# A change to a kernel

A Trainium2 kernel in Tile for eight cores. Each change is traced through the code before it is run; then its result is given, and at the end why.

## The inputs

From the reference program:

~~~python
kernel_name = 'mk_perceiver_d1_seqx_r4_9e3074'
~~~

The reference program's inputs, by name, type and shape, before any split over the cores:

~~~text
x: bfloat16 [4, 256, 256]
ctx_512: bfloat16 [4, 4096, 128]
L0_xattn_Wq: bfloat16 [256, 256]
L0_xattn_Wkv: bfloat16 [512, 128]
L0_xattn_Wo: bfloat16 [256, 256]
L0_attn_in_proj_w: bfloat16 [1024, 256]
L0_attn_conv_w: bfloat16 [512, 1, 4]
L0_attn_conv_b: bfloat16 [512]
L0_attn_x_proj_w: bfloat16 [48, 512]
L0_attn_dt_proj_w: bfloat16 [512, 16]
L0_attn_dt_proj_b: bfloat16 [512]
L0_attn_A_log: bfloat16 [512, 16]
L0_attn_D: bfloat16 [512]
L0_attn_out_proj_w: bfloat16 [256, 512]
L0_ffn_w_gate: bfloat16 [1024, 256]
L0_ffn_w_up: bfloat16 [1024, 256]
L0_ffn_w_down: bfloat16 [256, 1024]
~~~

## The kernel

This version passes the check below.

~~~python
from contextlib import ExitStack
import concourse.bass as bass
from concourse import mybir
from concourse.replica_groups import get_hbm_peer
AF = mybir.ActivationFunctionType
OP = mybir.AluOpType
AX = mybir.AxisListType
BF = mybir.dt.bfloat16
F32 = mybir.dt.float32
MAGIC = 12582912.0
EPS = 1e-5
PAIR = ("core_a", "core_b")
def input_shard_spec():
    return {
        "x": (PAIR, None, None),
        "ctx_512": (PAIR, None, None),
        "L0_xattn_Wq": ("hbm", None),
    }
def kernel(tc, ins, outs):
    with ExitStack() as es:
        _kernel(tc, ins, outs, es)
def _kernel(tc, ins, outs, es):
    nc = tc.nc
    V, S, G, PE = nc.vector, nc.scalar, nc.gpsimd, nc.tensor
    out = outs[0]
    CH = [128, 128]
    NCH = len(CH)
    OFF = [sum(CH[:c]) for c in range(NCH)]
    const = es.enter_context(tc.sbuf_pool(name="const", bufs=1))
    work = es.enter_context(tc.sbuf_pool(name="work", bufs=2))
    pacc = es.enter_context(tc.psum_pool(name="pacc", bufs=1))
    pm = es.enter_context(tc.psum_pool(name="pm", bufs=2))
    pw = es.enter_context(tc.psum_pool(name="pw", bufs=1))
    def ct(shape, dt, name):
        return const.tile(shape, dt, name=name)
    def ps(shape, dt=F32):
        return pm.tile(shape, dt, name="m", tag="m")
    def psw(shape, dt=F32):
        return pw.tile(shape, dt, name="w", tag="w")
    orecv = [ct([128, 2, CH[c]], BF, f"orecv{c}") for c in range(NCH)]
    precv = [ct([128, 256], BF, f"precv{c}") for c in range(NCH)]
    gath = [ct([CH[c] // 2, 8, 256], BF, f"gath{c}") for c in range(NCH)]
    fw = ct([128, 8, 768], BF, "fw")
    wgat = ct([128, 8, 4], F32, "wgat")
    cc = es.enter_context(
        tc.collective(
            replica_groups=[list(range(8))],
            shared_outs=[t[:] for t in orecv + precv + gath + [fw, wgat]],
            sems=3 * NCH + 2,
        )
    )
    x_sb = ct([128, 2, 256], BF, "x_sb")
    ctx_sb = ct([128, 32, 128], BF, "ctx_sb")
    wq_sb = ct([128, 256], BF, "wq_sb")
    wkv_sb = ct([128, 2, 128], BF, "wkv_sb")
    ctx_v = ins["ctx_512"][:, :, :].rearrange("b (p j) l -> p (b j) l", p=128)
    xv = ins["x"][:, :, :].rearrange("b (i p) d -> p (b i) d", p=128)
    nc.sync.dma_start(out=x_sb[:], in_=xv)
    nc.scalar.dma_start(out=ctx_sb[:, 0:4], in_=ctx_v[:, 0:4])
    nc.scalar.dma_start(out=wq_sb[:], in_=ins["L0_xattn_Wq"][:, :])
    spid = nc.sync.partition_id()
    hh = spid % 2
    ho = 1 - hh
    for w in range(2):
        nc.sync.dma_start(out=wkv_sb[:, w], in_=ins["L0_xattn_Wkv"][bass.ds(hh * 128 + 256 * w, 128), :])
    nc.sync.dma_start(out=ctx_sb[:, 4:12], in_=ctx_v[:, 4:12])
    nc.sync.dma_start(out=ctx_sb[:, 12:20], in_=ctx_v[:, 12:20])
    nc.sync.dma_start(out=ctx_sb[:, 20:32], in_=ctx_v[:, 20:32])
    S.preload_act_table_set("natural_log_exp_and_others")
    vpid = nc.vector.partition_id() % 2
    wo_sb = ct([128, 2, 2, 128], BF, "wo_sb")
    wip_sb = ct([128, 6, 256], BF, "wip_sb")
    cw_sb = ct([128, 4, 4], BF, "cw_sb")
    cbrow = ct([128, 512], BF, "cbrow")
    V.memset(cbrow[:], 0.0)
    xpw_sb = ct([48, 512], BF, "xpw_sb")
    dtw_sb = ct([128, 2, 16], BF, "dtw_sb")
    dtbrow = ct([128, 256], BF, "dtbrow")
    V.memset(dtbrow[:], 0.0)
    alog_sb = ct([128, 2, 16], BF, "alog_sb")
    dvec = ct([128, 2], BF, "dvec")
    wout_sb = ct([128, 2, 256], BF, "wout_sb")
    wsl = ct([128, 3, 256], BF, "wsl")
    wo = ins["L0_xattn_Wo"][:, :].rearrange("(k p) h -> p k h", p=128)
    ipw = ins["L0_attn_in_proj_w"]
    cw = ins["L0_attn_conv_w"]
    cb = ins["L0_attn_conv_b"]
    xpw = ins["L0_attn_x_proj_w"]
    for q, h in ((0, hh), (1, ho)):
        nc.sync.dma_start(
            out=wip_sb[:, 2 * q : 2 * q + 2, :],
            in_=ipw[bass.ds(h * 256, 256), :].rearrange("(k p) d -> p k d", p=128),
        )
        nc.sync.dma_start(
            out=cw_sb[:, 2 * q : 2 * q + 2, :],
            in_=cw[bass.ds(h * 256, 256), :, :].rearrange("(k p) o j -> p k (o j)", p=128),
        )
        nc.sync.dma_start(out=wo_sb[:, :, q, :], in_=wo[:, :, bass.ds(h * 128, 128)])
        nc.sync.dma_start(out=cbrow[0:1, q * 256 : q * 256 + 256], in_=cb[None, bass.ds(h * 256, 256)])
        nc.sync.dma_start(out=xpw_sb[:, q * 256 : q * 256 + 256], in_=xpw[:, bass.ds(h * 256, 256)])
    nc.sync.dma_start(
        out=wip_sb[:, 4:6, :], in_=ipw[bass.ds(hh * 256 + 512, 256), :].rearrange("(k p) d -> p k d", p=128)
    )
    nc.sync.dma_start(
        out=dtw_sb[:], in_=ins["L0_attn_dt_proj_w"][bass.ds(hh * 256, 256), :].rearrange("(k p) r -> p k r", p=128)
    )
    nc.sync.dma_start(out=dtbrow[0:1, :], in_=ins["L0_attn_dt_proj_b"][None, bass.ds(hh * 256, 256)])
    nc.sync.dma_start(
        out=alog_sb[:], in_=ins["L0_attn_A_log"][bass.ds(hh * 256, 256), :].rearrange("(k p) r -> p k r", p=128)
    )
    nc.sync.dma_start(
        out=dvec[:], in_=ins["L0_attn_D"][bass.ds(hh * 256, 256)].rearrange("(k p) -> p k", p=128)
    )
    nc.sync.dma_start(
        out=wout_sb[:],
        in_=ins["L0_attn_out_proj_w"][:, bass.ds(hh * 256, 256)].rearrange("(k p) e -> p k e", p=128),
    )
    fww = [ins["L0_ffn_w_gate"], ins["L0_ffn_w_up"], ins["L0_ffn_w_down"]]
    for i in range(2):
        nc.sync.dma_start(out=wsl[:, i], in_=fww[i][bass.ds(spid * 128, 128), :])
    nc.sync.dma_start(out=wsl[:, 2].rearrange("p (k i) -> p k i", k=2),
                      in_=fww[2][:, bass.ds(spid * 128, 128)].rearrange("(k p) i -> p k i", p=128))
    ident = ct([128, 128], BF, "ident")
    V.memset(ident[:], 0.0)
    G.affine_select(out=ident[:], in_=ident[:], compare_op=OP.not_equal, fill=1.0, base=0,
                    pattern=[[-1, 128]], channel_multiplier=1)
    m8 = ct([128, 8], F32, "m8")
    qmask = ct([128, 4], F32, "qmask")
    V.memset(m8[:], 1.0)
    G.affine_select(out=m8[:], in_=m8[:], compare_op=OP.is_ge, fill=0.0, base=0,
                    pattern=[[-16, 8]], channel_multiplier=1)
    G.affine_select(out=m8[:], in_=m8[:], compare_op=OP.is_ge, fill=0.0, base=15,
                    pattern=[[16, 8]], channel_multiplier=-1)
    blk1 = ct([128, 8], BF, "blk1")
    vaug = ct([128, 32, 8, 32], BF, "vaug")
    lastG = None
    for j in range(0, 32, 4):
        lastG = G.memset(vaug[:, j : j + 4, :, 16:32], 1.0)
    def transpose_to(dst, srcs, copy_eng=None, pool=None):
        n = len(srcs)
        p = srcs[0].shape[0]
        f = srcs[0].shape[1]
        t = (pool or ps)([128, n, p], BF)
        for k, s in enumerate(srcs):
            PE.transpose(t[:f, k, :], s, ident[:p, :p])
        if copy_eng is S:
            S.copy(dst, t[:f])
        else:
            V.tensor_copy(dst, t[:f])
    st = ct([128, 2, 6], F32, "st")
    mv = ct([128, 2, 2], F32, "mv")
    lv = ct([128, 2], F32, "lv")
    rs = ct([128, 2], F32, "rs")
    xn0 = ct([128, 2, 256], BF, "xn0")
    xcent = ct([128, 2, 256], BF, "xcent")
    wqT = ct([128, 2, 128], BF, "wqT")
    wkvT = ct([128, 2, 128], BF, "wkvT")
    x0T = ct([128, 2, 256], BF, "x0T")
    qbd = [ct([128, 4, CH[c]], BF, f"qbd{c}") for c in range(NCH)]
    def norm_x(i):
        V.tensor_scalar(xn0[:, i], x_sb[:, i], mv[:, i, 0:1], rs[:, i : i + 1], OP.subtract, OP.mult)
    def ln_x(i, norm=True):
        V.bn_stats(out=st[:, i], in_=x_sb[:, i])
        V.bn_aggr(out=mv[:, i], in_=st[:, i])
        S.activation(lv[:, i : i + 1], mv[:, i, 1:2], AF.Ln, bias=EPS)
        S.activation(rs[:, i : i + 1], lv[:, i : i + 1], AF.Exp, scale=-0.5)
        if norm:
            norm_x(i)
    def q_tr(i):
        transpose_to(x0T[:, :, i * 128 : i * 128 + 128], [xn0[:, i, 0:128], xn0[:, i, 128:256]])
    def q_mm(i):
        qps = ps([128, 128])
        for k in range(2):
            PE.matmul(qps[:], lhsT=wqT[:, k], rhs=x0T[:, k, i * 128 : i * 128 + 128], start=(k == 0), stop=(k == 1))
        last = None
        for c in range(NCH):
            if OFF[c] // 128 != i:
                continue
            o = OFF[c] % 128
            for g in range(4):
                src, m = qps[:, o : o + CH[c]], qmask[:, g : g + 1]
                if g >= 2 and i == 0:
                    S.mul(qbd[c][:, g], src, m)
                else:
                    last = V.tensor_scalar(qbd[c][:, g], src, m, None, OP.mult)
        return last
    kT = ct([128, 32, 128], BF, "kT")
    ksq = ctx_sb[:].rearrange("p (g a) b -> p g (a b)", a=4)
    cTs = {}
    hooks = {}
    def kv_tr(g, eng=None):
        cT = work.tile([128, 4, 128], BF, name="cT")
        transpose_to(cT[:], [ctx_sb[:, j] for j in range(4 * g, 4 * g + 4)], eng)
        cTs[g] = cT
    def k_mm(g, split=False):
        cT = cTs[g]
        kp = ps([128, 4, 128])
        PE.matmul(kp[:].rearrange("p a b -> p (a b)"), lhsT=wkvT[:, 0], rhs=cT[:].rearrange("p a b -> p (a b)"),
                  start=True, stop=True)
        if split:
            S.copy(kT[:, 4 * g : 4 * g + 2], kp[:, 0:2])
            V.tensor_copy(kT[:, 4 * g + 2 : 4 * g + 4], kp[:, 2:4])
        else:
            V.tensor_copy(kT[:, 4 * g : 4 * g + 4], kp[:])
    def k_sq(g):
        k = kT[:, 4 * g : 4 * g + 4].rearrange("p a b -> p (a b)")
        hooks["sq"] = (G if g < 7 else V).tensor_tensor(ksq[:, g], k, k, OP.mult)
        hooks["sq%d" % g] = hooks["sq"]
    def v_mm(g):
        cT = cTs.pop(g)
        vp = ps([128, 4, 128])
        for j in range(4):
            PE.matmul(vp[:, j], lhsT=cT[:, j], rhs=wkvT[:, 1], start=True, stop=True)
        hooks.setdefault("v" if g else "v0", None)
        r = V.tensor_copy(vaug[:, 4 * g : 4 * g + 4, :, 0:16], vp[:].rearrange("p j (h d) -> p j h d", d=16))
        if hooks["v" if g else "v0"] is None:
            hooks["v" if g else "v0"] = r
    def spin(dst, n, w=512, behind=None):
        for _ in range(n):
            m = PE.matmul(dst[:, 0:w], lhsT=warm[:, 0:128], rhs=warm[:, 0:w], start=True, stop=True)
            if behind is not None:
                queue_behind(m, behind)
    with tc.manual_schedule(engines={mybir.EngineType.PE, mybir.EngineType.Activation, mybir.EngineType.DVE}):
        warm = ct([128, 512], BF, "warm")
        V.memset(warm[:], 0.0)
        wps = ps([128, 512])
        spin(wps, 6)
        ln_x(0)
        kv_tr(0)
        transpose_to(wqT[:], [wq_sb[:, 0:128], wq_sb[:, 128:256]], S)
        V.tensor_tensor(qmask[:], m8[:, 0:4], m8[:, 4:8], OP.add)
        spin(wps, 1, 256)
        q_tr(0)
        transpose_to(wkvT[:], [wkv_sb[:, 0], wkv_sb[:, 1]], S)
        q_mm(0)
        spin(wps, 1, 256)
        k_mm(0, True)
        spin(wps, 1, 512)
    def queue_behind(ins, first):
        tc.add_manual_dep(ins.ins, first.ins.name,
                          mybir.DependencyInfo(mybir.DependencyClass.NoSync, mybir.DependencyReason.DATA))
    accs = [None] * NCH
    def attention(c, pS):
        T = CH[c]
        nk = 128 // T
        ns = 32 // nk
        acc = pacc.tile([128, 2, T], F32, name="acc", tag="acc")
        accs[c] = acc
        ptile = {}
        def scores(i):
            s = pS.tile([128, 2, nk, 4 * T], F32, name="s", tag="s")
            for kk in range(nk):
                for rg in range(2):
                    r = slice(64 * rg, 64 * rg + 64)
                    PE.matmul(s[:, rg, kk], lhsT=kT[r, i * nk + kk], rhs=qbd[c][r].rearrange("p g t -> p (g t)"),
                              start=True, stop=True)
            p = work.tile([128, 2, nk, 4, T], BF, name="p", tag="p", bufs=4)
            e = S.activation(p[:].rearrange("p a k g t -> p a (k g t)"), s[:].rearrange("p a k f -> p a (k f)"),
                             AF.Exp, scale=0.25)
            if i == 3:
                hooks.setdefault("s", e)
            ptile[i] = p
        def pv(i):
            p = ptile.pop(i)
            for kk in range(nk):
                j = i * nk + kk
                for rg in range(2):
                    for g in range(4):
                        hooks["pv"] = PE.matmul(acc[32 * g : 32 * g + 32, rg], lhsT=vaug[:, j, 4 * rg + g], rhs=p[:, rg, kk, g],
                                  start=(j == 0 and rg == 0), stop=(j == 31), tile_position=(0, 32 * g),
                                  skip_group_check=True)
        for i in range(0, ns + 2, 2):
            for d in range(2):
                if i + d < ns:
                    scores(i + d)
            yield
            for d in range(2):
                if i >= 2:
                    pv(i - 2 + d)
            yield
    LIMIT = (4.0 * 42.0) ** 2
    flags = []
    def score_flag():
        G.tensor_copy(blk1[:], m8[:])
        qs = []
        for c in range(NCH):
            t = ct([128, 512], BF, f"qsq{c}")
            q = qbd[c][:].rearrange("p g t -> p (g t)")
            V.tensor_tensor(t[:], q, q, OP.mult)
            qs.append(t)
        for t in qs[1:]:
            V.tensor_tensor(qs[0][:], qs[0][:], t[:], OP.max)
        qm = ct([128, 2], BF, "qm")
        def head_max(t, i):
            p = ps([128, 32])
            for j in range(4):
                PE.matmul(p[:, 8 * j : 8 * j + 8], lhsT=t[:, 128 * j : 128 * j + 128], rhs=blk1[:],
                          start=(j == 0), stop=(j == 3), skip_group_check=True)
            V.tensor_reduce(qm[:, i : i + 1], p[:], AX.X, OP.max)
        V.tensor_tensor(ksq[:, 0:2], ksq[:, 0:2], ksq[:, 2:4], OP.max)
        yield
        head_max(qs[0][:], 0)
        V.tensor_tensor(ksq[:, 0:2], ksq[:, 0:2], ksq[:, 4:6], OP.max)
        V.tensor_tensor(ksq[:, 0], ksq[:, 0], ksq[:, 1], OP.max)
        yield
        k_sq(7)
        V.tensor_tensor(ksq[:, 0], ksq[:, 0], ksq[:, 6], OP.max)
        V.tensor_tensor(ksq[:, 0], ksq[:, 0], ksq[:, 7], OP.max)
        yield
        head_max(ksq[:, 0], 1)
        yield
        p = ps([1, 2, 128])
        for i in range(2):
            PE.matmul(p[:, i], lhsT=qm[:, i : i + 1], rhs=ident[:], start=(i == 0), stop=(i == 1), skip_group_check=True)
        top = ct([1, 2], F32, "top")
        V.tensor_reduce(top[:], p[:], AX.X, OP.max)
        yield
        flag = ct([1, 1], mybir.dt.int32, "flag")
        V.tensor_scalar(flag[:], top[:, 0:1], top[:, 1:2], LIMIT, OP.mult, OP.is_gt)
        flags.append(nc.values_load(
            flag[0:1, 0:1], min_val=0, max_val=1))
        yield
    def safe_attention(c):
        T = CH[c]
        acc = accs[c]
        ones = work.tile([128, 128], BF, name="gone", bufs=1)
        V.memset(ones[:], 1.0)
        mx = work.tile([128, 8], F32, name="gmax", bufs=1)
        V.memset(mx[:], -3.0e38)
        bm = work.tile([128, 8], F32, name="gbm", bufs=1)
        qz = work.tile([128, 2, 4, T], BF, name="qz", bufs=1)
        V.memset(qz[:], 0.0)
        for rg in range(2):
            r = slice(64 * rg, 64 * rg + 64)
            V.tensor_copy(qz[r, rg], qbd[c][r])
        with tc.For_i(0, 8) as b:
            for h in range(8):
                s = ps([T, 512])
                PE.matmul(s[:], lhsT=qz[:, h // 4, h % 4], rhs=kT[:, bass.ds(b * 4, 4)].rearrange("p a b -> p (a b)"),
                          start=True, stop=True)
                V.tensor_reduce(bm[0:T, h : h + 1], s[:], AX.X, OP.max)
            V.tensor_tensor(mx[0:T], mx[0:T], bm[0:T], OP.max)
        V.tensor_scalar(mx[0:T], mx[0:T], -1.0, None, OP.mult)
        dm = work.tile([128, 8, T], BF, name="dm", bufs=1)
        for h in range(8):
            V.tensor_scalar(dm[0:T, h], ident[0:T, 0:T], mx[0:T, h : h + 1], None, OP.mult)
        PE.matmul(acc[:].rearrange("p a t -> p (a t)"), lhsT=warm[:, 0:128], rhs=warm[:, 0 : 2 * T],
                  start=True, stop=False, skip_group_check=True)
        with tc.For_i(0, 32) as j:
            vj = work.tile([128, 8, 32], BF, name="vj", bufs=1)
            V.tensor_copy(vj[:], vaug[:, bass.ds(j, 1)].rearrange("p a h e -> p (a h) e"))
            for rg in range(2):
                s = ps([128, 4 * T])
                PE.matmul(s[:], lhsT=ones[0:T], rhs=dm[0:T, 4 * rg : 4 * rg + 4].rearrange("p h t -> p (h t)"),
                          start=True, stop=False)
                PE.matmul(s[:], lhsT=kT[:, bass.ds(j, 1)].rearrange("p a b -> p (a b)"),
                          rhs=qz[:, rg].rearrange("p g t -> p (g t)"), start=False, stop=True)
                e = work.tile([128, 4, T], BF, name="sp")
                S.activation(e[:].rearrange("p g t -> p (g t)"), s[:], AF.Exp, scale=0.25)
                for g in range(4):
                    PE.matmul(acc[32 * g : 32 * g + 32, rg],
                              lhsT=vj[:, 4 * rg + g], rhs=e[:, g],
                              start=False, stop=False, tile_position=(0, 32 * g), skip_group_check=True)
    W = {}
    def prep_mamba():
        def tr(dst, srcs):
            transpose_to(dst, srcs, None, psw)
        anat = ct([128, 2, 16], F32, "anat")
        queue_behind(S.activation(anat[:], alog_sb[:], AF.Exp), hooks["s"])
        W["anat"] = anat
        o128 = ct([128, 128], BF, "o128")
        G.memset(o128[:], 1.0 / 256.0)
        W["o128"] = o128
        onesrow = ct([128, 128], BF, "onesrow")
        G.memset(onesrow[:], 1.0)
        W["onesrow"] = onesrow
        xnT = ct([128, 2, 4 + 256], BF, "xnT")
        G.memset(xnT[:, :, 0:4], 0.0)
        W["xnT"] = xnT
        hst = ct([128, 32], BF, "hst")
        G.memset(hst[:], 0.0)
        W["hst"] = hst
        W["selx"] = []
        for c in range(NCH):
            TO, off = CH[c] // 2, OFF[c] % 128
            selx = ct([128, 128 // TO, TO], BF, f"selx{c}")
            for r in range(128 // TO):
                sx = V.tensor_copy(selx[:, r], ident[:, bass.ds(offs[c, "own"] + off, TO)])
                queue_behind(sx, hooks["v"])
            W["selx"].append(selx)
        ln_x(1)
        yield
        for i in range(2):
            G.tensor_scalar(xcent[:, i], x_sb[:, i], mv[:, i, 0:1], 1.0, OP.subtract, OP.mult)
        wop = ct([128, 2, 2, 8, 32], BF, "wop")
        V.memset(wop[:], 0.0)
        for k in range(2):
            V.tensor_copy(wop[:, k, :, :, 0:16], wo_sb[:, k].rearrange("p q (h d) -> p q h d", d=16))
        woT = ct([128, 4, 2, 128], BF, "woT")
        for k in range(2):
            tr(woT[:, :, k],
                         [wop[:, k, q, 4 * s : 4 * s + 4].rearrange("p h e -> p (h e)")
                          for q in range(2) for s in range(2)])
            yield
        woTc = ct([128, 4, 256], BF, "woTc")
        wsum = ct([128, 4], F32, "wsum")
        V.tensor_reduce(wsum[:], woT[:].rearrange("p s k d -> p s (k d)"), AX.X, OP.add)
        V.tensor_scalar(wsum[:], wsum[:], -1.0 / 256.0, None, OP.mult)
        for s in range(4):
            V.tensor_scalar(woTc[:, s], woT[:, s].rearrange("p k d -> p (k d)"), wsum[:, s : s + 1], None, OP.add)
        W["woT"], W["woTc"] = woT, woTc
        q_tr(1)
        yield
        q_mm(1)
        yield
        wcT = ct([128, 2, 4, 4, 128], BF, "wcT")
        wzT = ct([128, 2, 2, 128], BF, "wzT")
        cwf = ct([128, 4, 4], F32, "cwf")
        V.tensor_copy(cwf[:], cw_sb[:])
        for b in range(4):
            wt = work.tile([128, 4, 256], BF, name="wt")
            for j in range(4):
                V.tensor_scalar(wt[:, j], wip_sb[:, b], cwf[:, b, j : j + 1], None, OP.mult)
            for k in range(2):
                tr(wcT[:, k, b], [wt[:, j, k * 128 : k * 128 + 128] for j in range(4)])
                yield
        for b in range(2):
            tr(wzT[:, :, b], [wip_sb[:, 4 + b, k * 128 : k * 128 + 128] for k in range(2)])
            yield
        W["wcT"], W["wzT"] = wcT, wzT
        ones48 = ct([48, 128], BF, "ones48")
        G.memset(ones48[:], 1.0)
        selB = ct([48, 2, 8, 16], BF, "selB")
        for w in range(2):
            G.affine_select(out=selB[:, w], in_=ones48[:].rearrange("p (r n) -> p r n", n=16),
                            compare_op=OP.is_equal, fill=0.0, base=-16 - 16 * w,
                            pattern=[[0, 8], [-1, 16]], channel_multiplier=1)
        dtwT = ct([16, 2, 128], BF, "dtwT")
        tr(dtwT[:], [dtw_sb[:, b] for b in range(2)])
        yield
        wbc = ct([128, 4, 2, 128], BF, "wbc")
        wdt = ct([128, 4, 256], BF, "wdt")
        for k in range(4):
            pb = psw([128, 2, 256])
            PE.matmul(pb[:, 0], lhsT=xpw_sb[:, k * 128 : k * 128 + 128],
                      rhs=selB[:].rearrange("p w r n -> p (w r n)"), start=True, stop=True)
            PE.matmul(pb[:, 1], lhsT=xpw_sb[0:16, k * 128 : k * 128 + 128],
                      rhs=dtwT[:].rearrange("p b e -> p (b e)"), start=True, stop=True)
            V.tensor_copy(wbc[:, k].rearrange("p w c -> p (w c)"), pb[:, 0])
            V.tensor_copy(wdt[:, k], pb[:, 1])
            yield
        W["wbc"], W["wdt"] = wbc, wdt
        onesr = work.tile([128, 2048], BF, name="raw", tag="raw", bufs=2)
        G.memset(onesr[:], 1.0)
        sel1 = ct([128, 16, 8, 16], BF, "sel1")
        G.affine_select(out=sel1[:], in_=onesr[:].rearrange("p (g e n) -> p g e n", g=16, e=8),
                        compare_op=OP.is_equal, fill=0.0, base=0,
                        pattern=[[-8, 16], [-1, 8], [0, 16]], channel_multiplier=1)
        selT = ct([128, 16, 128], BF, "selT")
        G.affine_select(out=selT[:], in_=onesr[:].rearrange("p (g e) -> p g e", g=16),
                        compare_op=OP.is_ge, fill=0.0, base=0,
                        pattern=[[128, 16], [-16, 128]], channel_multiplier=1)
        G.affine_select(out=selT[:], in_=selT[:], compare_op=OP.is_ge, fill=0.0, base=15,
                        pattern=[[-128, 16], [16, 128]], channel_multiplier=-1)
        anat = W["anat"]
        aneg = ct([128, 2, 16], BF, "aneg")
        V.tensor_scalar(aneg[:], anat[:], -1.0, None, OP.mult)
        selA = ct([128, 2, 16, 8, 16], BF, "selA")
        for b in range(2):
            sa = G.tensor_tensor(selA[:, b].rearrange("p g e n -> p (g e) n"),
                                 sel1[:].rearrange("p g e n -> p (g e) n"),
                                 aneg[:, b : b + 1, :].to_broadcast([128, 128, 16]), OP.mult)
            queue_behind(sa, hooks["sq6"])
        W["sel1"], W["selT"], W["selA"] = sel1, selT, selA
        yield
        dvf = ct([128, 2], F32, "dvf")
        V.tensor_copy(dvf[:], dvec[:])
        diagD = ct([128, 2, 128], BF, "diagD")
        for b in range(2):
            V.tensor_scalar(diagD[:, b], ident[:], dvf[:, b : b + 1], None, OP.mult)
        W["diagD"] = diagD
        woutT = ct([128, 2, 256], BF, "woutT")
        for k in range(2):
            tr(woutT[:, :, k * 128 : k * 128 + 128],
                         [wout_sb[:, k, b * 128 : b * 128 + 128] for b in range(2)])
            yield
        W["woutT"] = woutT
    def prep_ffn0():
        wsum = ct([128, 4], F32, "wsumf")
        G.memset(wsum[:], 0.0)
        for i in range(3):
            V.tensor_reduce(wsum[:, i : i + 1], wsl[:, i], AX.X, OP.add, apply_absolute_value=True)
        sem = cc.sems[3 * NCH + 1]
        inc = cc.remote_dma_broadcast_einops(wgat[:], wsum[:], remote_sem=sem, repeat="R p f -> S p R f")
        cc.wait_inc(sem, inc, acquire=[wgat[:]])
    def prep_ffn():
        onesf = ct([128, 128], F32, "onesf")
        G.memset(onesf[:], 1.0)
        mp = ps([128, 8, 4])
        PE.matmul(mp[:].rearrange("p r i -> p (r i)"), lhsT=onesf[:], rhs=wgat[:].rearrange("p r i -> p (r i)"),
                  start=True, stop=True)
        ms = ct([128, 4], F32, "ms")
        V.tensor_reduce(ms[:], mp[:].rearrange("p r i -> p i r"), AX.X, OP.add)
        yield
        wm = ct([128, 3], F32, "wm")
        V.tensor_scalar(wm[:], ms[:, 0:3], 1.0 / 262144.0, EPS, OP.mult, OP.max)
        wr = ct([128, 3], F32, "wr")
        V.reciprocal(wr[:], wm[:])
        tp = ct([128, 2, 3, 256], BF, "tp")
        for i in range(3):
            V.tensor_scalar(tp[:, 0, i], wsl[:, i], wr[:, i : i + 1], 0.5, OP.mult, OP.is_gt)
            V.tensor_scalar(tp[:, 1, i], wsl[:, i], wr[:, i : i + 1], -0.5, OP.mult, OP.is_lt)
        V.tensor_tensor(tp[:, 0], tp[:, 0], tp[:, 1], OP.subtract)
        yield
        fsend = ct([128, 768], BF, "fsend")
        transpose_to(fsend[:].rearrange("p (a b) -> p a b", b=128),
                     [tp[:, 0, i, k * 128 : k * 128 + 128] for i in range(3) for k in range(2)])
        inc = cc.remote_dma_broadcast_einops(fw[:], fsend[:], remote_sem=cc.sems[3 * NCH], repeat="R p f -> S p R f")
        cc.wait_inc(cc.sems[3 * NCH], inc, acquire=[fw[:]])
        cst = ct([128, 2], F32, "cst")
        V.tensor_tensor(cst[:, 0:1], wm[:, 0:1], wm[:, 0:1], OP.mult)
        V.tensor_scalar(cst[:, 0:1], cst[:, 0:1], wm[:, 1:2], None, OP.mult)
        V.tensor_scalar(cst[:, 1:2], wm[:, 2:3], 1.0 / 127.0, None, OP.mult)
        W["cst"] = cst
    def pair_send(dst, src, sem):
        for arm in tc.SwitchCoreId([mybir.EngineType.Pool], n=128):
            pr = get_hbm_peer(arm.pa)
            cc.remote_dma(dst, src, remote_sem=sem, dma_engine_mask=pr.peer_dma_mask,
                          pid=pr.peer_pid, routing_id=pr.peer_routing_id)
        cc.wait_inc(sem, 16, acquire=[dst])
    def voff(c, nm):
        TO = CH[c] // 2
        return nc.vector.snap(vpid * TO if nm == "own" else (1 - vpid) * TO)
    offs = {(c, nm): voff(c, nm) for c in range(NCH) for nm in ("own", "peer")}
    oowns = {}
    def front(c):
        T = CH[c]
        acc = accs[c]
        with tc.If(flags[0] != 0):
            safe_attention(c)
        den = work.tile([128, 2, T], F32, name="den", bufs=1)
        V.stream_shuffle(den[:].rearrange("p a t -> p (a t)"), acc[:].rearrange("p a t -> p (a t)"),
                         mask=[16 + (i % 16) for i in range(32)])
        S.activation(den[:], den[:], AF.Ln, scale=2.0**-12)
        S.activation(den[:], den[:], AF.Exp, scale=-1.0)
        oown = const.tile([128, 2, T], BF, name=f"oown{c}")
        V.scalar_tensor_tensor(oown[:], acc[:], 2.0**-12, den[:], OP.mult, OP.mult)
        if c == NCH - 1:
            spin(ps([128, 512]), 5, 512, hooks["pv"])
        pair_send(orecv[c][:], oown[:], cc.sems[3 * c])
        oowns[c] = oown
    def rest(n, c):
        if c == NCH - 1:
            spin(hooks["rest"], n, 512, hooks["mm"])
    def mid(c, extra=None):
        last = c == NCH - 1
        def pz(shape, dt=F32):
            return extra.tile(shape, dt, name="t", tag="t") if extra is not None else ps(shape, dt)
        T = CH[c]
        TO = T // 2
        nsp = 128 // TO
        t0 = OFF[c]
        ti, off = t0 // 128, t0 % 128
        oown = oowns[c]
        osets = [oown[:, 0], oown[:, 1], orecv[c][:, 0], orecv[c][:, 1]]
        x1 = ps([128, 2, T])
        for s in range(-1, 4):
            if s == 2:
                if last:
                    hooks["rest"] = pacc.tile([128, 512], F32, name="rest", tag="acc")
                rest(2, c)
                yield
            for k in range(2):
                if s < 0:
                    hooks["mm"] = PE.matmul(x1[:, k], lhsT=xcent[:, ti, k * 128 : k * 128 + 128], rhs=ident[:, off : off + T],
                              start=(k == 0), stop=False, skip_group_check=True)
                else:
                    hooks["mm"] = PE.matmul(x1[:, k], lhsT=W["woTc"][:, s, k * 128 : k * 128 + 128], rhs=osets[s],
                              start=False, stop=(s == 3), skip_group_check=True)
        yield
        sq = work.tile([128, 2, T], BF, name="sq")
        S.activation(sq[:], x1[:], AF.Square)
        vp = ps([128, T])
        for k in range(2):
            hooks["mm"] = PE.matmul(vp[:], lhsT=W["o128"][:], rhs=sq[:, k], start=(k == 0), stop=(k == 1))
        rest(5, c)
        rstd = work.tile([128, T], F32, name="rstd")
        S.activation(rstd[:], vp[:], AF.Ln, bias=EPS)
        S.activation(rstd[:], rstd[:], AF.Exp, scale=-0.5)
        xnT = W["xnT"]
        V.tensor_tensor(xnT[:, :, 4 + t0 : 4 + t0 + T], x1[:],
                        rstd[:, None, :].to_broadcast([128, 2, T]), OP.mult)
        yield
        def clamp(src, n, nm):
            xc = work.tile([128, n, T], BF, name=f"xc{nm}")
            V.tensor_scalar(xc[:], src, -40.0, None, OP.max)
            return xc
        def silu(xc, n, nm):
            e = work.tile([128, n, T], F32, name=f"e{nm}", bufs=1)
            S.activation(e[:], xc[:], AF.Exp, scale=-1.0)
            S.activation(e[:], e[:], AF.Ln, bias=1.0)
            sg = work.tile([128, n, T], BF, name=f"sg{nm}")
            S.activation(sg[:], e[:], AF.Exp, scale=-1.0)
            o = work.tile([128, n, T], BF, name=f"sl{nm}")
            V.tensor_tensor(o[:], xc[:], sg[:], OP.mult)
            return o
        xp = ps([128, 4, T])
        for b in range(4):
            for j in range(4):
                for k in range(2):
                    a = 4 + t0 - 3 + j
                    PE.matmul(xp[:, b], lhsT=W["wcT"][:, k, b, j], rhs=xnT[:, k, a : a + T],
                              start=(j == 0 and k == 0), stop=False, skip_group_check=True)
            PE.matmul(xp[:, b], lhsT=cbrow[:, b * 128 : b * 128 + 128], rhs=W["onesrow"][:, 0:T],
                      start=False, stop=True, skip_group_check=True)
            yield
        xa = silu(clamp(xp[:], 4, "x"), 4, "x")
        zp = ps([128, 2, T])
        for b in range(2):
            for k in range(2):
                hooks["mm"] = PE.matmul(zp[:, b], lhsT=W["wzT"][:, k, b], rhs=xnT[:, k, 4 + t0 : 4 + t0 + T],
                          start=(k == 0), stop=(k == 1))
        rest(10, c)
        zc = clamp(zp[:], 2, "z")
        yield
        dp = ps([128, 2, T])
        for b in range(2):
            for k in range(4):
                PE.matmul(dp[:, b], lhsT=W["wdt"][:, k, b * 128 : b * 128 + 128], rhs=xa[:, k],
                          start=(k == 0), stop=False, skip_group_check=True)
            PE.matmul(dp[:, b], lhsT=dtbrow[:, b * 128 : b * 128 + 128], rhs=W["onesrow"][:, 0:T],
                      start=False, stop=True, skip_group_check=True)
        bcp = ps([128, 2, T])
        for w in range(2):
            for k in range(4):
                hooks["mm"] = PE.matmul(bcp[:, w], lhsT=W["wbc"][:, k, w], rhs=xa[:, k],
                                        start=(k == 0), stop=(k == 3))
        rest(6, c)
        yield
        de = work.tile([128, 2, T], F32, name="de")
        V.tensor_scalar(de[:], dp[:], 30.0, None, OP.min)
        S.activation(de[:], de[:], AF.Exp)
        S.activation(de[:], de[:], AF.Ln, bias=1.0)
        delta = work.tile([128, 2, T], BF, name="delta")
        V.tensor_tensor(delta[:], dp[:], de[:], OP.max)
        bc = work.tile([128, 2, T], BF, name="bc")
        V.tensor_copy(bc[:], bcp[:])
        dx = work.tile([128, 2, T], BF, name="dx")
        V.tensor_tensor(dx[:], delta[:], xa[:, 0:2], OP.mult)
        yield
        zs = silu(zc, 2, "z")
        y = psw([128, 2, T])
        NG = 512 // T
        first = True
        for b in range(2):
            PE.matmul(y[:, b], lhsT=W["diagD"][:, b], rhs=xa[:, b], start=(b == 0), stop=False,
                      skip_group_check=True)
        batches = [(b, g0) for b in range(2) for g0 in range(0, 16, NG)]
        def load(b, g0):
            zz = pz([128, NG, T])
            for g in range(NG):
                PE.matmul(zz[:, g], lhsT=W["selA"][:, b, g0 + g].rearrange("p e n -> p (e n)"),
                          rhs=delta[:, b], start=True, stop=True)
            dA = work.tile([128, NG, T + 2], BF, name="dA", bufs=3)
            G.memset(dA[:, :, 0:2], 0.0)
            S.activation(dA[:, :, 2:], zz[:], AF.Exp)
            bx = ps([128, NG, T])
            for g in range(NG):
                PE.matmul(bx[:, g], lhsT=W["sel1"][:, g0 + g].rearrange("p e n -> p (e n)"),
                          rhs=dx[:, b], start=True, stop=True)
            dB = work.tile([128, NG, T + 2], BF, name="dB", bufs=3)
            G.memset(dB[:, :, 0:1], 0.0)
            G.tensor_copy(dB[:, :, 1], W["hst"][:, b * 16 + g0 : b * 16 + g0 + NG])
            if last:
                bxs = work.tile([128, NG, T], BF, name="bxs", bufs=2)
                S.copy(bxs[:], bx[:])
                bx = bxs
            V.tensor_tensor(dB[:, :, 2:], bx[:], bc[:, 0:1, :].to_broadcast([128, NG, T]), OP.mult)
            return dA, dB
        def scan(b, g0, dA, dB):
            h = work.tile([128, NG, T + 2], BF, name="h", bufs=3)
            V.tensor_tensor_scan(h[:].rearrange("p g t -> p (g t)"), dA[:].rearrange("p g t -> p (g t)"),
                                 dB[:].rearrange("p g t -> p (g t)"), 0.0, OP.mult, OP.add)
            if c + 1 < NCH:
                G.tensor_copy(W["hst"][:, b * 16 + g0 : b * 16 + g0 + NG], h[:, :, T + 1])
            hc = work.tile([128, NG, T], BF, name="hc", bufs=3)
            eng = G if last and (g0 + NG < 16 or b == 0) else V
            eng.tensor_tensor(hc[:], h[:, :, 2:], bc[:, 1:2, :].to_broadcast([128, NG, T]), OP.mult)
            return hc
        def add_y(b, g0, hc):
            for g in range(NG):
                PE.matmul(y[:, b], lhsT=W["selT"][:, g0 + g], rhs=hc[:, g],
                          start=False, stop=(g0 + g == 15), skip_group_check=True)
        nxt, late = load(*batches[0]), None
        for n, bg in enumerate(batches):
            cur, nxt = nxt, load(*batches[n + 1]) if n + 1 < len(batches) else None
            hc = scan(*bg, *cur)
            if late is not None:
                add_y(*late)
            late = (*bg, hc)
            yield
        add_y(*late)
        y2 = {}
        for nm in ("peer", "own"):
            t = work.tile([128, 2, nsp, TO], BF, name=f"y2{nm}", bufs=1)
            for r in range(nsp):
                V.tensor_tensor(t[:, :, r], y[:, :, bass.ds(offs[c, nm], TO)], zs[:, :, bass.ds(offs[c, nm], TO)], OP.mult)
            y2[nm] = t
        y2s[c] = y2
    y2s = {}
    def out_proj(c):
        T = CH[c]
        TO = T // 2
        nsp = 128 // TO
        t0 = OFF[c]
        ti, off = t0 // 128, t0 % 128
        oown = oowns[c]
        y2 = y2s[c]
        odup = work.tile([128, 4, nsp, TO], BF, name="odup")
        selx = W["selx"][c]
        for r in range(nsp):
            V.tensor_copy(odup[:, 0:2, r], oown[:, :, bass.ds(offs[c, "own"], TO)])
            V.tensor_copy(odup[:, 2:4, r], orecv[c][:, :, bass.ds(offs[c, "own"], TO)])
        x2p = ps([128, 256])
        PE.matmul(x2p[:], lhsT=selx[:].rearrange("p r t -> p (r t)"), rhs=x_sb[:, ti], start=True, stop=False)
        for s in range(4):
            PE.matmul(x2p[:], lhsT=odup[:, s].rearrange("p r t -> p (r t)"),
                      rhs=W["woT"][:, s].rearrange("p k d -> p (k d)"), start=False, stop=False)
        yield
        pp = ps([128, 256])
        for b in range(2):
            PE.matmul(pp[:], lhsT=y2["peer"][:, b].rearrange("p r t -> p (r t)"), rhs=W["woutT"][:, b],
                      start=(b == 0), stop=(b == 1))
        psend = const.tile([128, 256], BF, name=f"psend{c}")
        hooks["psend"] = V.tensor_copy(psend[:], pp[:])
        pair_send(precv[c][:], psend[:], cc.sems[3 * c + 1])
        for b in range(2):
            hooks["mm"] = PE.matmul(x2p[:], lhsT=y2["own"][:, b].rearrange("p r t -> p (r t)"), rhs=W["woutT"][:, b],
                                    start=False, stop=(b == 1))
        rest(8, c)
        x2 = const.tile([128, 256], F32, name=f"x2{c}")
        V.tensor_tensor(x2[:], x2p[:], precv[c][:], OP.add)
        x2s[c] = x2
    x2s = {}
    def ffn(c, pf):
        def ps(shape, dt=F32):
            return pf.tile(shape, dt, name="f", tag="f")
        T = CH[c]
        TO = T // 2
        nsp = 128 // TO
        HW = 1024 // nsp
        t0 = OFF[c]
        x2 = x2s[c]
        sm = work.tile([128, 24], F32, name="sm")
        mean, var = sm[:, 6:7], sm[:, 7:8]
        V.bn_stats(out=sm[:, 0:6], in_=x2[:])
        V.bn_aggr(out=sm[:, 6:8], in_=sm[:, 0:6])
        xc = work.tile([128, 256], F32, name="fxc")
        V.tensor_scalar(xc[:], x2[:], mean, None, OP.subtract)
        amax = sm[:, 8:9]
        V.tensor_reduce(amax, xc[:], AX.X, OP.max, apply_absolute_value=True)
        lnv, rstd, sd = sm[:, 9:10], sm[:, 10:11], sm[:, 11:12]
        S.activation(lnv, var, AF.Ln, bias=EPS)
        S.activation(sd, lnv, AF.Exp, scale=0.5)
        S.activation(rstd, lnv, AF.Exp, scale=-0.5)
        flo, f = sm[:, 12:13], sm[:, 13:14]
        V.tensor_scalar(sd, sd, EPS, None, OP.mult)
        V.tensor_scalar(flo, amax, sd, 1.0 / 127.0, OP.max, OP.mult)
        V.reciprocal(f, flo)
        qf = work.tile([128, 256], F32, name="qf")
        V.tensor_scalar(qf[:], xc[:], f, MAGIC, OP.mult, OP.add)
        q = work.tile([128, 256], BF, name="q")
        hooks["q"] = V.tensor_scalar(q[:], qf[:], -MAGIC, None, OP.add)
        ax, cf, ci = sm[:, 14:15], sm[:, 15:16], sm[:, 16:17]
        V.tensor_tensor(ax, rstd, flo, OP.mult)
        V.tensor_scalar(cf, ax, ax, W["cst"][:, 0:1], OP.mult, OP.mult)
        V.tensor_tensor(cf, cf, ax, OP.mult)
        V.reciprocal(ci, cf)
        V.tensor_scalar(ci, ci, EPS, None, OP.mult)
        yield
        qT = work.tile([128, 2, TO], BF, name="qT")
        qtp = ps([128, 2, 128], BF)
        for k in range(2):
            PE.transpose(qtp[:, k], q[:, k * 128 : k * 128 + 128], ident[:])
        hooks["qT"] = V.tensor_copy(qT[:], qtp[:, :, 0:TO])
        gp, up = ps([128, HW]), ps([128, HW])
        for w, dst in ((0, gp), (1, up)):
            for k in range(2):
                for h in range(nsp):
                    hooks["mm"] = PE.matmul(dst[TO * h : TO * h + TO].rearrange("p (a b) -> p a b", b=128), lhsT=qT[:, k],
                              rhs=fw[:, h * (HW // 128) : (h + 1) * (HW // 128), w * 256 + k * 128 : w * 256 + k * 128 + 128],
                              start=(k == 0), stop=(k == 1), tile_position=(0, TO * h), skip_group_check=True)
        rest(4, c)
        yield
        r2 = work.tile([128, HW], F32, name="r2", bufs=1)
        S.activation(r2[:], gp[:], AF.Relu)
        S.activation(r2[:], r2[:], AF.Square)
        H = work.tile([128, HW], F32, name="H", bufs=1)
        V.tensor_tensor(H[:], r2[:], up[:], OP.mult)
        ah0, ah = sm[:, 17:18], sm[:, 18:19]
        V.tensor_reduce(ah0, H[:], AX.X, OP.max, apply_absolute_value=True)
        for q0 in (0, 64):
            V.tensor_tensor(ah[q0 : q0 + 64], ah0[0:64], ah0[64:128], OP.max)
        f2, s2 = sm[:, 19:20], sm[:, 20:21]
        V.tensor_scalar(f2, ah, ci, 1.0 / 127.0, OP.max, OP.mult)
        V.reciprocal(f2, f2)
        if c < NCH - 1:
            V.tensor_scalar(s2, ah, cf, EPS, OP.mult, OP.max)
            V.tensor_scalar(s2, s2, W["cst"][:, 1:2], None, OP.mult)
        yield
        V.tensor_scalar(H[:], H[:], f2, MAGIC, OP.mult, OP.add)
        q2 = work.tile([128, HW], BF, name="q2")
        hooks["q2"] = V.tensor_scalar(q2[:], H[:], -MAGIC, None, OP.add)
        if c == NCH - 1:
            V.tensor_scalar(s2, ah, cf, EPS, OP.mult, OP.max)
            V.tensor_scalar(s2, s2, W["cst"][:, 1:2], None, OP.mult)
        yield
        q2T = work.tile([128, HW // 128, 128], BF, name="q2T")
        pool = ps if c == NCH - 1 else lambda sh, dt=F32: pm.tile(sh, dt, name="m", tag="m")
        gate = hooks["mm"]
        t = pool([128, HW // 128, 128], BF)
        for j in range(HW // 128):
            m = PE.transpose(t[:, j], q2[:, j * 128 : j * 128 + 128], ident[:])
            if c < NCH - 1:
                queue_behind(m, gate)
        if c == NCH - 1:
            V.tensor_copy(q2T[:], t[:])
        else:
            S.copy(q2T[:], t[:])
        dn = pool([TO, 256])
        nj = HW // 128
        for h in range(nsp):
            for j in range(nj):
                hooks["mm"] = PE.matmul(dn[:], lhsT=q2T[:, j, TO * h : TO * h + TO], rhs=fw[:, h * nj + j, 512:768],
                                        start=(h == 0 and j == 0), stop=(h == nsp - 1 and j == nj - 1))
        yield
        fin = const.tile([TO, 256], BF, name=f"fin{c}")
        V.scalar_tensor_tensor(fin[:], dn[:], s2[0:TO], x2[0:TO], OP.mult, OP.add)
        yield
        inc = cc.remote_dma_broadcast_einops(gath[c][:], fin[:], remote_sem=cc.sems[3 * c + 2],
                                             repeat="R p f -> S p R f")
        cc.wait_inc(cc.sems[3 * c + 2], inc, acquire=[gath[c][:]])
        for h in range(2):
            eng = nc.scalar if (h and c == NCH - 1) else nc.sync
            eng.dma_start(
                out=out[:, t0 + h * TO : t0 + h * TO + TO, :].rearrange("b p d -> p b d"),
                in_=gath[c][:].rearrange("p (b h) d -> p h b d", h=2)[:, h],
            )
    def run(*gens, rounds=1000):
        gens = [list(g) for g in gens]
        while gens and rounds:
            rounds -= 1
            for e in list(gens):
                for _ in range(e[1]):
                    try:
                        next(e[0])
                    except StopIteration:
                        gens.remove(e)
                        break
    def step(g, n=1):
        for _ in range(n):
            next(g, None)
    only_pe = {mybir.EngineType.PE}
    with tc.psum_pool(name="pS", bufs=2) as pS:
        a0, a1 = attention(0, pS), attention(1, pS)
        pm0, fl, m0, pf0 = prep_mamba(), score_flag(), mid(0), prep_ffn()
        with tc.manual_schedule(engines=only_pe):
            for n in range(17):
                next(a0)
                if n == 0:
                    v_mm(0)
                    k_sq(0)
                if n == 1:
                    k_mm(1)
                next(a0)
                for g in range(1, 8):
                    if n == 2 * g - 1:
                        v_mm(g)
                        if g < 7:
                            k_sq(g)
                    if n == 2 * g - 2 and g > 1:
                        k_mm(g)
                    if n == max(2 * g - 3, 0):
                        kv_tr(g)
                if n >= 2:
                    with tc.issue_after(hooks["v"].ins):
                        step(pm0)
                        if n >= 11:
                            step(fl)
                        if n == 14:
                            prep_ffn0()
            spin(pm.tile([128, 512], F32, name="m", tag="m"), 6)
            with tc.high_priority():
                step(fl, 9)
        with tc.high_priority():
            front(0)
        with tc.issue_after(hooks["v"].ins):
            step(pm0)
        for n in range(17):
            if n:
                if n <= 8:
                    with tc.issue_after(hooks["v"].ins):
                        step(pm0)
                if n in (6, 8):
                    step(pf0)
                else:
                    with tc.high_priority():
                        step(m0, 4 if n == 4 else 1)
            next(a1)
            next(a1)
        step(pf0, 9)
        with tc.high_priority():
            step(m0, 9)
        with tc.high_priority():
            front(1)
    with tc.psum_pool(name="pt", bufs=2) as pt, tc.psum_pool(name="pf", bufs=2) as pf:
        m1, f0 = mid(1, pt), ffn(0, pf)
        with tc.high_priority():
            step(m1, 6)
        step(out_proj(0), 9)
        for n in range(2):
            with tc.high_priority():
                step(m1, 2)
            step(f0)
        op1 = out_proj(1)
        with tc.high_priority():
            step(m1, 20)
            step(op1, 9)
        f1 = ffn(1, pf)
        with tc.issue_after(hooks["psend"].ins):
            step(f0)
        with tc.high_priority():
            step(f1, 2)
        with tc.issue_after(hooks["qT"].ins):
            step(f0)
        step(f0)
        rest(6, 1)
        with tc.high_priority():
            step(f1, 2)
        with tc.issue_after(hooks["q2"].ins):
            step(f0, 9)
        with tc.high_priority():
            step(f1, 9)
~~~

## The check

Each version is built for the chip and then run in the instruction-level simulator with its race detector on. The run must end, and the outputs must be finite and agree with the reference within bounds. A version can fail by a data race, a semaphore race, a deadlock, NaN or inf, wrong values, a read of memory that it has not written, or a refusal by the build. The simulator fills memory that was never written with NaN and refuses most reads of bytes that still belong to an earlier tile. Tile gives a tile its slot at its first write; tiles of one tag take their slots in the order in which the code first writes them, while other ready work may be reordered; a deadlock over slots is found when the kernel is built.

## Change 1, to the kernel above

~~~diff
--- before.py
+++ after.py
@@ -685,7 +685,7 @@
                 G.tensor_copy(W["hst"][:, b * 16 + g0 : b * 16 + g0 + NG], h[:, :, T + 1])
             hc = work.tile([128, NG, T], BF, name="hc", bufs=3)
             eng = G if last and (g0 + NG < 16 or b == 0) else V
-            eng.tensor_tensor(hc[:], h[:, :, 2:], bc[:, 1:2, :].to_broadcast([128, NG, T]), OP.mult)
+            hooks["hc"] = eng.tensor_tensor(hc[:], h[:, :, 2:], bc[:, 1:2, :].to_broadcast([128, NG, T]), OP.mult)
             return hc
         def add_y(b, g0, hc):
             for g in range(NG):
@@ -737,7 +737,7 @@
         for b in range(2):
             hooks["mm"] = PE.matmul(x2p[:], lhsT=y2["own"][:, b].rearrange("p r t -> p (r t)"), rhs=W["woutT"][:, b],
                                     start=False, stop=(b == 1))
-        rest(8, c)
+        rest(16, c)
         x2 = const.tile([128, 256], F32, name=f"x2{c}")
         V.tensor_tensor(x2[:], x2p[:], precv[c][:], OP.add)
         x2s[c] = x2
@@ -798,15 +798,17 @@
         H = work.tile([128, HW], F32, name="H", bufs=1)
         V.tensor_tensor(H[:], r2[:], up[:], OP.mult)
         ah0, ah = sm[:, 17:18], sm[:, 18:19]
+        E = V if c == NCH - 1 else G
+        yield
         V.tensor_reduce(ah0, H[:], AX.X, OP.max, apply_absolute_value=True)
         for q0 in (0, 64):
-            V.tensor_tensor(ah[q0 : q0 + 64], ah0[0:64], ah0[64:128], OP.max)
+            E.tensor_tensor(ah[q0 : q0 + 64], ah0[0:64], ah0[64:128], OP.max)
         f2, s2 = sm[:, 19:20], sm[:, 20:21]
-        V.tensor_scalar(f2, ah, ci, 1.0 / 127.0, OP.max, OP.mult)
+        E.tensor_scalar(f2, ah, ci, 1.0 / 127.0, OP.max, OP.mult)
         V.reciprocal(f2, f2)
         if c < NCH - 1:
-            V.tensor_scalar(s2, ah, cf, EPS, OP.mult, OP.max)
-            V.tensor_scalar(s2, s2, W["cst"][:, 1:2], None, OP.mult)
+            E.tensor_scalar(s2, ah, cf, EPS, OP.mult, OP.max)
+            E.tensor_scalar(s2, s2, W["cst"][:, 1:2], None, OP.mult)
         yield
         V.tensor_scalar(H[:], H[:], f2, MAGIC, OP.mult, OP.add)
         q2 = work.tile([128, HW], BF, name="q2")
@@ -927,6 +929,8 @@
             step(m1, 20)
             step(op1, 9)
         f1 = ffn(1, pf)
+        with tc.issue_after(hooks["hc"].ins):
+            step(f0)
         with tc.issue_after(hooks["psend"].ins):
             step(f0)
         with tc.high_priority():
@@ -934,9 +938,9 @@
         with tc.issue_after(hooks["qT"].ins):
             step(f0)
         step(f0)
-        rest(6, 1)
+        rest(3, 1)
         with tc.high_priority():
-            step(f1, 2)
+            step(f1, 3)
         with tc.issue_after(hooks["q2"].ins):
             step(f0, 9)
         with tc.high_priority():
~~~

### Trace

1. The diff, in order.
   - `scan`: `hooks["hc"]` now names the product instruction. No operand changes.
   - `out_proj`: `rest(8, c)` becomes `rest(16, c)`, so there are eight more matmuls into the `rest` tile of `pacc` (tag `acc`) when c = 1.
   - `ffn`: a new `yield` after `H`. The `ah` max, the `f2` scale and the `s2` scales use `E`, which is `G` for c = 0 and `V` for c = 1. Columns 17 to 20 of `sm` are touched.
   - Driver: a new `step(f0)` under `issue_after(hooks["hc"].ins)`.
   - Driver: `rest(6, 1)` becomes `rest(3, 1)`, and `step(f1, 2)` becomes `step(f1, 3)`.

2. `hooks["hc"]`. Is it set before it is read, and by which engine? The read follows `step(m1, 20)`, which runs `mid(1)` to its end. With T = 128, `NG = 512 // T` is 4, so `batches` has eight entries: (0,0), (0,4), (0,8), (0,12), (1,0), (1,4), (1,8), (1,12). For `last`, the first seven go to `G`: four by `b == 0`, and three because g0 + 4 is 4, 8 or 12. For (1,12) the sum is 16 and b is 1, so `eng` is `V`. The hook therefore holds a VectorE instruction of core step c = 1, traced before its use.

3. What does `issue_after` bind? It adds an edge for instructions on the hook's own engine. In the new f0 step these are `r2` (two ScalarE activations, not bound) and `H` (VectorE, bound). The last `hc` needs `h`, `bc` and a slot of tag `hc`, and `bc` comes from `bcp`. Nothing in `mid(1)` reads a tile of `ffn(0)`, so the edge from `hc` to `H` closes no cycle by data.

4. Could slots close one? `pf` has two buffers of tag `f`. `ffn(0)` writes `qtp`, `gp`, `up` in that order, and `up` takes the slot of `qtp` once `qT` is copied. `mid(1)` never uses `pf`. `out_proj(1)` does not use `pf` either. The first `f` tile of `ffn(1)` is its `qtp`, which takes the slot of `gp` after the first `r2` activation. Its `gp` takes the slot of `up` after `H`. `H` waits only for `hc`, so both are freed. Before the change `H` sat behind `psend`, which itself follows `hc`, so the new edge is the looser one.

5. The generator count. `ffn` now yields after `ci` (1), after the gate and up matmuls (2), after `H` (3), after `s2` (4), after `q2` (5), after `dn` (6) and after `fin` (7).
   - f0: the loop over n takes yields 1 and 2; the `hc` block takes 3; the `psend` block 4; the `qT` block 5; the bare `step(f0)` 6; `step(f0, 9)` the rest, including the broadcast.
   - f1: `step(f1, 2)` takes 1 and 2, which sets `hooks["qT"]`; `step(f1, 3)` takes 3, 4, 5, which sets `hooks["q2"]` for c = 1; `step(f1, 9)` finishes.

   Is `hooks["q2"]` then stale at the `q2` block? Had the count stayed at 2, it would name f0's instruction. With 3 it names f1's, as it did before.

6. Tags with one buffer, `r2` and `H`. f0 writes them at trip 3 and last reads `H` at trip 5 through the `MAGIC` scale and `q2`, inside the `qT` block. f1 first writes them in `step(f1, 3)`, later in the code. Does the `qT` edge bar the release? f0's `q2` follows f1's `qT`, and f1's `qT` needs only f1's `qtp`, which step 4 gives a slot. There is no loop. `sm`, `q2` and `q2T` have two buffers for two users.

7. `rest(16, 1)`. The tile `hooks["rest"]` is allocated in `mid(1)` as `[128, 512]` F32, one bank of 2048 bytes. Each spin uses `w` = 512, `start=True`, on `warm`, which was set to 0.0. Sixteen writes to one bank by one engine are ordered on TensorE's queue, and nobody reads the tile. Could a later tile take the bank? Only tag `acc` uses `pacc`, and none comes after. `hooks["mm"]` at that point is the last `x2p` matmul, already traced. For c = 0, `rest` does nothing. `rest(3, 1)` uses the same tile; `hooks["mm"]` is then f0's last `dn` matmul, assigned on f0's trip 6 just before. The edge runs backwards in trace order, so it holds.

8. The GpSimd operands. `sm` is SBUF F32, and no PSUM tile reaches `E`: `H`, `ah0`, `ah`, `ci`, `cf` and `W["cst"]` are all SBUF. `gp` and `up` stay with ScalarE and VectorE. The pointer scalars are F32 `[128, 1]` paired with immediates, a form that `G.tensor_scalar` takes for `xcent`. `V.tensor_reduce` and `V.reciprocal` remain on VectorE. The ops `max` and `mult` are ordinary; the Trainium skill's GPSIMD reference lists max among elementwise work that GpSimd can do, only slower.

9. Partition offsets: `E.tensor_tensor(ah[q0 : q0 + 64], ah0[0:64], ah0[64:128], OP.max)`. For q0 = 0 the output is partitions 0 to 63, for q0 = 64 it is 64 to 127. The inputs start at 0 and 64, with 64 channels each. Is that legal on GpSimd? The starts are multiples of 32 and dim 0 alone carries the partitions. The compiler refusal NCC_IBIR297 for unequal starts, in the VectorE page, would hit the `V` form too, and that form is present for c = 1. The Trainium skill does not say that GpSimd refuses unequal starts.

10. Ordering among GpSimd instructions. The Trainium skill's GPSIMD page warns that consecutive Pool instructions are no barrier between the eight cores. The q0 = 64 write may be done by other cores than those that read partitions 64 to 127 of `ah` for `f2`. Does anything order them? The accesses are through one tile, and Tile tracks read-after-write on it and emits every semaphore; nothing here is inside a critical section. The chain is reduce (V), two maxes (G), `f2` (G), reciprocal (V), then `H` scaling (V); each link is a tracked overlap on `sm`. `ah0` is written for all 128 partitions by the reduce.

11. `s2` for c = 0. It is written by `G` at column 20 before `yield` 4, and read at `fin` as `s2[0:TO]` on VectorE. `cf` (column 15) and `ci` (column 16) come from f0's first trip. `W["cst"]` is filled by `step(pf0, 9)`, well before. For c = 1 the late branch still writes `s2` on `V`. No value changes: same operands, same ops, and fp32 max and mult.

12. Pool also carries `pair_send` for c = 1. The f0 GpSimd work depends on the reduce, which is queued behind `psend`; the send depends on `psend` and not on f0. So the send is likely not held behind f0.

13. Weighing. The riskiest new access is the GpSimd max with inputs at partitions 0 and 64 followed by the `f2` read. It is closed by Tile's tracked dependency on `sm`. The remaining doubt is a builder rule for such operands on GpSimd. The yield counts, hooks and slots agree, so the forecast is a pass.

Verdict before the run: it passes the check (chance of passing: 80 in 100).

### Result

The version was refused by the build.

~~~text
AssertionError: tensor_tensor on nc.gpsimd: max with in0 dt.float32, in1 dt.float32 and out dt.float32 has no Pool-engine datapath: with a floating-point out the Pool engine runs only pow, or add, subtract and mult on floating-point inputs (neuron-cc: NCC_IBIR766 "the Pool engine only supports pow/add/subtract/mult for float TensorTensor", or NCC_IXCG966 / NCC_IXCG083 when in0 is a 32- or 64-bit integer); use nc.vector.tensor_tensor
~~~

## Trying a fix

The message refuses a `tensor_tensor` max on `nc.gpsimd` with float32 inputs and output: there the Pool engine runs only pow, add, subtract and mult. In `ffn`, `E = V if c == NCH - 1 else G` makes `E` GpSimd for c = 0, and the change turned the line for `ah[q0 : q0 + 64]` from `V.tensor_tensor` into `E.tensor_tensor` with `OP.max`. `sm` is F32, so `ah0` and `ah` give the dtypes of the message. Step 8 took max for ordinary there. The repair puts this max back on VectorE, which ran it before; no mult or add form replaces it. The other max tensor_tensor lines use `V`. The three `E.tensor_scalar` lines are a different instruction, which the message does not name, so they keep the move to GpSimd.

~~~diff
--- before.py
+++ after.py
@@ -803,5 +803,5 @@
         V.tensor_reduce(ah0, H[:], AX.X, OP.max, apply_absolute_value=True)
         for q0 in (0, 64):
-            E.tensor_tensor(ah[q0 : q0 + 64], ah0[0:64], ah0[64:128], OP.max)
+            V.tensor_tensor(ah[q0 : q0 + 64], ah0[0:64], ah0[64:128], OP.max)
         f2, s2 = sm[:, 19:20], sm[:, 20:21]
         E.tensor_scalar(f2, ah, ci, 1.0 / 127.0, OP.max, OP.mult)
~~~

The patched line is the form that passed before the change, so this refusal goes. Tile orders the VectorE max before the GpSimd scales through `sm`, and the hooks, yields and slots stay as traced. The new exposure is a second refusal that the first one hid: `f2` and `s2` still use max in a GpSimd `tensor_scalar`, with a pointer scalar, a form that the passing kernel never used there. That doubt outweighs the others, but a pass is more likely. Chance of passing: 77 in 100.

The patched version passed the check.

The run confirms that the max on VectorE removes the refusal, and that the build accepts max with a pointer scalar in a GpSimd `tensor_scalar`, the form that the forecast doubted; the patched version was not run on a chip. The patch cures the fault. It gives up one part of the change: for c = 0 the two `ah` maxes are back on VectorE, while the three scale lines stay on GpSimd. The printed code shows no other place to mend.

## Why change 1 failed

The deciding rule comes from the message: the Pool engine has a short list of operations for a floating-point `tensor_tensor`, and max is not among them. Before the change nothing broke it, because every `tensor_tensor` max, the `ah` max included, stood on `V`. The rule belongs to that instruction: with the max back on `V`, the build accepted `E.tensor_scalar` with `OP.max` on `G`.

On a chip. The build refuses this version, so no program exists and nothing reaches a chip.

The trace in hindsight. Step 8 failed: "The ops `max` and `mult` are ordinary". It took support from the GPSIMD page's engine table, which lists add, mul and max together and calls Pool slower. That table sends such work to VectorE and compares speed; the step took it as proof that Pool has a float max in `tensor_tensor`, and the message settles that it has none.

The printed code gave a hint: the passing kernel's `tensor_tensor` calls on `G` (`k_sq`, `selA`, `hc`) use `OP.mult`, while its maxes are on `V`. For `G.tensor_scalar`, step 8 matched operand form alone, since the `xcent` call uses `subtract` and `mult`. The patched version bears its conclusion out there: max in `tensor_scalar` passed on GpSimd. Step 8's "paired with immediates" fits only two of the three lines: the last `s2` line has a pointer scalar and `None`. Step 11 speaks of the `s2` scales, and it holds.

Step 9 feared the wrong refusal. It said NCC_IBIR297 would hit the `V` form, yet the kernel before the change has that form for both values of c and passes the check, and so does the patched version, so that refusal does not come in this check. Step 13's remaining doubt, a builder rule for these operands, named the right line but tied the risk to the operands, not to the operation.

The yield counts in step 5 recount correctly.

To carry over. When a change moves an elementwise instruction from VectorE to GpSimd, check the ALU operation and dtype for that very instruction, as well as its memory and partitions: with a floating-point output, `tensor_tensor` there runs only pow, or add, subtract and mult on floating-point inputs, so a float max is refused, while `tensor_scalar` with max passed.
